# A change to a kernel

A Trainium2 kernel in Tile for eight cores. Each change is traced through the code before it is run; then its result is given, and at the end why.

## The reference

~~~python
import numpy as np
import jax
import jax.numpy as jnp
def _softmax(x, axis=-1):
    return jax.nn.softmax(x, axis=axis)
def _gelu(x):
    return jax.nn.gelu(x, approximate=True)
def _silu(x):
    return jax.nn.silu(x)
def _sigmoid(x):
    return jax.nn.sigmoid(x)
def _layernorm(x, axis=-1, eps=1e-05):
    m = jnp.mean(x, axis=axis, keepdims=True)
    v = jnp.var(x, axis=axis, keepdims=True)
    return (x - m) / jnp.sqrt(v + eps)
def _scatter_add(tgt, idx, src, axis=0):
    return tgt.at[idx].add(src)
def _segment_sum(src, seg, n):
    return jax.ops.segment_sum(src, seg, n)
kernel_name = 'mk_adaln_d1_jaxref_r4_cf851a'
def setup_float32(seed: int=0):
    np.random.seed(seed)
    _w = jnp.asarray
    def _L0_attn_setup():
        import jax, jax.numpy as jnp
        import numpy as np
        B, SQ, H = (2, 512, 512)
        NH = 16
        HN = H // NH
        key = jax.random.key(0)
        ks = jax.random.split(key, 6)
        query = jax.random.normal(ks[0], (B, SQ, H), dtype=jnp.float32)
        k_in = jax.random.normal(ks[1], (B, SQ, H), dtype=jnp.float32)
        v_in = jax.random.normal(ks[2], (B, SQ, H), dtype=jnp.float32)
        Wqkv = jax.random.normal(ks[3], (3 * H, H), dtype=jnp.float32) * (1.0 / np.sqrt(H))
        Wproj = jax.random.normal(ks[4], (H, H), dtype=jnp.float32) * (1.0 / np.sqrt(H))
        bproj = jnp.zeros((H,), dtype=jnp.float32)
        return {'query': query, 'key': k_in, 'value': v_in, 'Wqkv': Wqkv, 'Wproj': Wproj, 'bproj': bproj}
    _L0_attn_in = _L0_attn_setup()
    def _L0_ffn_setup():
        import jax, jax.numpy as jnp
        import numpy as np
        B, S, D, H = (4, 512, 512, 2048)
        def fwht(x):
            orig_shape = x.shape
            n = orig_shape[-1]
            x = x.reshape(-1, n)
            h = 1
            while h < n:
                xb = x.reshape(-1, n // (2 * h), 2, h)
                a = xb[:, :, 0, :]
                b = xb[:, :, 1, :]
                x = jnp.stack([a + b, a - b], axis=2).reshape(-1, n)
                h *= 2
            scale = jnp.asarray(1.0 / np.sqrt(n), dtype=x.dtype)
            return (x * scale).reshape(orig_shape)
        key = jax.random.key(0)
        kx, k1, k2, k3 = jax.random.split(key, 4)
        x = jax.random.normal(kx, (B, S, D), dtype=jnp.float32)
        W1 = jax.random.normal(k1, (H, D), dtype=jnp.float32) * (1.0 / np.sqrt(D))
        W2 = jax.random.normal(k2, (D, H), dtype=jnp.float32) * (1.0 / np.sqrt(H))
        W3 = jax.random.normal(k3, (H, D), dtype=jnp.float32) * (1.0 / np.sqrt(D))
        return {'x': x, 'W1': W1, 'W2': W2, 'W3': W3}
    _L0_ffn_in = _L0_ffn_setup()
    _L0_c = _w((lambda *s: np.random.randn(*s).astype(np.float32) * 0.05)(2, 512))
    _L0_wmod = _w((lambda *s: np.random.randn(*s).astype(np.float32) * 0.05)(512, 6 * 512) * 512 ** (-0.5))
    _d = {'L0_attn_query': _L0_attn_in['query'], 'L0_attn_key': _L0_attn_in['key'], 'L0_attn_value': _L0_attn_in['value'], 'L0_attn_Wqkv': _L0_attn_in['Wqkv'], 'L0_attn_Wproj': _L0_attn_in['Wproj'], 'L0_attn_bproj': _L0_attn_in['bproj'], 'L0_ffn_W1': _L0_ffn_in['W1'], 'L0_ffn_W2': _L0_ffn_in['W2'], 'L0_ffn_W3': _L0_ffn_in['W3'], 'L0_c': _L0_c, 'L0_wmod': _L0_wmod}
    _x0 = _d['L0_attn_query']
    _d['L0_attn_query'] = jax.random.normal(jax.random.fold_in(jax.random.key(0), 1), (2, 2048, 512), dtype=_x0.dtype)
    del _x0
    return _d
def reference_float32(L0_attn_query, L0_attn_key, L0_attn_value, L0_attn_Wqkv, L0_attn_Wproj, L0_attn_bproj, L0_ffn_W1, L0_ffn_W2, L0_ffn_W3, L0_c, L0_wmod):
    def _L0_attn_ref(query, key, value, Wqkv, Wproj, bproj):
        import jax, jax.numpy as jnp
        import numpy as np
        B, SQ, H = (2, 512, 512)
        NH = 16
        HN = H // NH
        b, sq, h = query.shape
        nh, hn = (NH, HN)
        norm = 1.0 / jnp.sqrt(jnp.asarray(hn, query.dtype))
        x = jnp.transpose(query, (1, 0, 2)).reshape(sq * b, h)
        mixed = x @ Wqkv.T
        mixed = mixed.reshape(sq, b, nh, 3, hn)
        q = mixed[..., 0, :]
        k = mixed[..., 1, :]
        v = mixed[..., 2, :]
        q = q.reshape(sq, b * nh, hn).transpose(1, 0, 2)
        k = k.reshape(sq, b * nh, hn).transpose(1, 0, 2)
        v = v.reshape(sq, b * nh, hn).transpose(1, 0, 2)
        attn = jnp.einsum('gqd,gkd->gqk', q, k) * norm
        attn = jax.nn.softmax(attn, axis=-1)
        ctx = jnp.einsum('gqk,gkd->gqd', attn, v)
        ctx = ctx.reshape(nh, b, sq, hn)
        ctx = jnp.transpose(ctx, (2, 1, 0, 3)).reshape(sq * b, h)
        out = ctx @ Wproj.T + bproj
        out = out.reshape(sq, b, h)
        return jnp.transpose(out, (1, 0, 2))
    def _L0_ffn_ref(x, W1, W2, W3):
        import jax, jax.numpy as jnp
        import numpy as np
        B, S, D, H = (4, 512, 512, 2048)
        def fwht(x):
            orig_shape = x.shape
            n = orig_shape[-1]
            x = x.reshape(-1, n)
            h = 1
            while h < n:
                xb = x.reshape(-1, n // (2 * h), 2, h)
                a = xb[:, :, 0, :]
                b = xb[:, :, 1, :]
                x = jnp.stack([a + b, a - b], axis=2).reshape(-1, n)
                h *= 2
            scale = jnp.asarray(1.0 / np.sqrt(n), dtype=x.dtype)
            return (x * scale).reshape(orig_shape)
        up_gate = jnp.einsum('bsd,hd->bsh', x, W1)
        up_lin = jnp.einsum('bsd,hd->bsh', x, W3)
        hidden = jax.nn.silu(up_gate) * up_lin
        hidden = fwht(hidden)
        out = jnp.einsum('bsh,dh->bsd', hidden, W2)
        return out
    x = L0_attn_query
    mod = (_silu(L0_c) @ L0_wmod).reshape(L0_c.shape[0], 6, 1, -1)
    sa, ca, ga, sb, cb, gb = (mod[:, 0], mod[:, 1], mod[:, 2], mod[:, 3], mod[:, 4], mod[:, 5])
    ga = (2 * (ga >= 0) - 1) * jnp.maximum(jnp.abs(ga), 0.25)
    gb = (2 * (gb >= 0) - 1) * jnp.maximum(jnp.abs(gb), 0.25)
    h = _layernorm(x, axis=-1) * (1 + ca) + sa
    x = x + ga * _L0_attn_ref(h, L0_attn_key, L0_attn_value, L0_attn_Wqkv, L0_attn_Wproj, L0_attn_bproj)
    h = _layernorm(x, axis=-1) * (1 + cb) + sb
    x = x + gb * _L0_ffn_ref(h, L0_ffn_W1, L0_ffn_W2, L0_ffn_W3)
    return x
_drawn_inputs = setup_float32
def setup_float32(seed=0):
    import zlib
    import numpy as np
    out = dict(_drawn_inputs(seed))
    spreads = {'L0_attn_bproj': (0.0, 1.191)}
    factors = {'L0_attn_Wqkv': 3.951, 'L0_attn_Wproj': 3.93}
    for name, (base, spread) in spreads.items():
        noise = np.random.default_rng([zlib.crc32(name.encode()), seed]).standard_normal(out[name].shape)
        drawn = base * np.exp(spread * noise) if base else spread * noise
        out[name] = jnp.asarray(drawn.astype(out[name].dtype))
    for name, factor in factors.items():
        out[name] = (out[name] * factor).astype(out[name].dtype)
    return out
def setup_inputs():
    return {k: jnp.asarray(v).astype(jnp.bfloat16) for k, v in setup_float32(0).items()}
def reference(**inputs):
    out = reference_float32(**{k: v.astype(jnp.float32) for k, v in inputs.items()})
    return jax.tree.map(lambda v: v.astype(jnp.bfloat16), out)
~~~

## The kernel

This version passes the check below. Parts that the changes do not touch are left out, as marked.

~~~python
import contextlib
import numpy as np
import ml_dtypes
import concourse.bass as bass
import concourse.tile as tile
from concourse import mybir
BF = mybir.dt.bfloat16
F32 = mybir.dt.float32
AF = mybir.ActivationFunctionType
ALU = mybir.AluOpType
ET = mybir.EngineType
GROUPS = [list(range(8))]
NORM = 1.0 / float(np.sqrt(32.0))
SHIFT = 62.0
EPS = 1e-5
PIECES = [(0, 64), (512, 64), (1024, 64), (1536, 64)]
PIECE_OF = [0, 0, 1, 1, 2, 2, 3, 3]
LAST_QC = (1, 3, 5, 7)
def input_shard_spec():
    eight = ("core_a", "core_b", "hbm")
    return {
        "L0_ffn_W1": (eight, None),
        "L0_ffn_W3": (eight, None),
        "L0_ffn_W2": (eight, None),
        "L0_attn_Wproj": (eight, None),
    }
def _hadamard(n):
    h = np.ones((1, 1), np.float32)
    while h.shape[0] < n:
        h = np.block([[h, h], [h, -h]])
    return h
def kernel(tc, ins, outs):
# ... lines 33 to 45 left out
    with contextlib.ExitStack() as st:
        const = st.enter_context(tc.sbuf_pool(name="const", bufs=1))
        work = st.enter_context(tc.sbuf_pool(name="work", bufs=2))
        ppool = st.enter_context(tc.sbuf_pool(name="ppool", bufs=2))
        psum = st.enter_context(tc.psum_pool(name="psum", bufs=1))
        pv = {}
        spool = [None, None]
        rot = [["MA", "MB"], 0]
        held = [None]
        def open_phase(name, banks):
            if spool[0] is not None:
                spool[1].close()
            spool[1] = contextlib.ExitStack()
            spool[0] = spool[1].enter_context(tc.psum_pool(name=name, bufs=1))
            rot[0] = banks
            rot[1] = 0
        slow = {}
        last = [None]
        now = [0]
        pending = {}
        def mtile(shape, dtype, name):
            banks = rot[0]
            order = [banks[(rot[1] + i) % len(banks)] for i in range(len(banks))]
            order = [t for t in order if t != held[0]]
            tag = next((t for t in order if slow.get(t, 0) <= now[0]), order[0])
            rot[1] = banks.index(tag) + 1
            last[0] = tag
            slow.pop(tag, None)
            if tag in pending:
                pending.pop(tag)()
            return (psum if tag == "MA" else spool[0]).tile(shape, dtype, name=name, tag=tag)
        def hold():
            held[0] = last[0]
        def release():
            held[0] = None
        st.callback(lambda: spool[1].close())
        open_phase("psA", ["MA", "MC"])
        xb = [const.tile([128, 8, 512], BF, name=f"xb{i}", tag="og", bufs=2) for i in range(2)]
        wm = [const.tile([128, 4, 512], BF, name=f"wm{i}", tag="fw", bufs=2) for i in range(2)]
        wmr = const.tile([128, 4, 256], BF, name="wmr")
        call = const.tile([12, 128], BF, name="call")
        ident = const.tile([128, 128], BF, name="ident")
        had = const.tile([128, 128], BF, name="had")
        bp = const.tile([1, 512], BF, name="bp")
        xr = const.tile([128, 4, 512], BF, name="xr")
        def load_x(eng, n0, n):
            eng.dma_start(
                out=xb[n0 // 8][:, n0 % 8 : n0 % 8 + n, :],
                in_=xf[bass.ds(b_own * 2048 + 128 * n0, 128 * n), :].rearrange("(n p) d -> p n d", p=128),
            )
# ... lines 96 to 104 left out
        WT = const.tile([128, 4, 4, 96], BF, name="WT")
# ... lines 106 to 111 left out
        mhalf = const.tile([128, 4], F32, name="mhalf")
        nc.vector.memset(mhalf[:], -0.5)
        Vaug = const.tile([128, 16, 4, 33], BF, name="Vaug")
        nc.vector.memset(Vaug[:, :, :, 32:33], 1.0)
        ones = const.tile([1, 128], BF, name="ones")
        nc.vector.memset(ones[:], 1.0)
        warm = const.tile([128, 512], BF, name="warm")
        nc.vector.memset(warm[:], 0.0)
        hT = const.tile([128, 4, 2048], BF, name="hT")
        mv = const.tile([128, 16, 2], F32, name="mv")
        KT = const.tile([128, 2048], BF, name="KT")
        QT = const.tile([128, 2048], BF, name="QT")
        WR = const.tile([128, 4, 3, 128], BF, name="WR")
        sT = const.tile([128, 12], BF, name="sT")
        msc = const.tile([128, 8], F32, name="msc")
        def pe_warm(n):
            wt = psum.tile([128, 512], F32, name="wt", tag="PV")
            for _ in range(n):
                nc.tensor.matmul(wt[:], warm[:, 0:128], warm[:], start=True, stop=True)
        xns = {}
        def ln_chunk(j):
            xc = xb[j // 2][:, 4 * (j % 2) : 4 * (j % 2) + 4, :]
            xn = work.tile([128, 4, 512], BF, name="xn")
            stt = work.tile([128, 4, 6], F32, name="stt")
            ve = work.tile([128, 4], F32, name="ve")
            rs = work.tile([128, 4], F32, name="rs")
# ... lines 138 to 152 left out
        def h_chunk(j, engs):
            xn = xns.pop(j)
            for c2 in range(2):
                T = mtile([128, 2, 512], BF, "T")
# ... lines 157 to 178 left out
        def mod_own():
            th = const.tile([12, 128], F32, name="th")
            nc.scalar.activation(out=th[:], in_=call[:], func=AF.Tanh, scale=0.5)
            sl = const.tile([12, 128], F32, name="sl")
            slb = const.tile([12, 128], BF, name="slb")
# ... lines 184 to 202 left out
        def reorder_w():
            for t, eng in ((1, nc.scalar), (0, nc.gpsimd), (2, nc.scalar)):
                o = WR[:, :, t, :].rearrange("p c (i d) -> p c i d", i=4)
                i = WT[:, :, :, 32 * t : 32 * t + 32]
                if eng is nc.scalar:
                    eng.copy(o, i)
                else:
                    eng.tensor_copy(o, i)
        W13s = const.tile([128, 2, 4, 256], BF, name="W13s")
        W2s = const.tile([128, 16, 64], BF, name="W2s")
        Wps = const.tile([128, 4, 64], BF, name="Wps")
        W13 = const.tile([128, 8, 2, 4, 256], BF, name="W13")
        W2g = const.tile([128, 8, 16, 64], BF, name="W2g")
        PM = const.tile([128, 8, 512], BF, name="PM")
        pms = const.tile([128, 512], BF, name="pms")
        ga = const.tile([128, 512], F32, name="ga")
        gb = const.tile([128, 512], F32, name="gb")
        cb1 = const.tile([128, 512], F32, name="cb1")
        sb = const.tile([128, 512], F32, name="sb")
        def broadcast(dst, src, pattern="R p f -> S p R f", stream=None):
            with tc.collective(replica_groups=GROUPS, shared_outs=[dst], sems=1, stream=stream) as cc:
                inc = cc.remote_dma_broadcast_einops(dst, src, remote_sem=cc.sems[0], repeat=pattern)
                cc.wait_inc(cc.sems[0], inc, acquire=[dst])
        def weights_load():
            nc.sync.dma_start_transpose(out=W2s[:], in_=ins["L0_ffn_W2"][:, :])
            nc.sync.dma_start_transpose(out=Wps[:], in_=ins["L0_attn_Wproj"][:, :])
            nc.sync.dma_start_transpose(out=W13s[:, 0], in_=ins["L0_ffn_W1"][:, :])
            nc.sync.dma_start_transpose(out=W13s[:, 1], in_=ins["L0_ffn_W3"][:, :])
            nc.sync.dma_start(out=had[:], in_=had_d[:, :])
            nc.sync.dma_start(
                out=wmr[:], in_=wmod[:, bass.ds(pid * 256 + 1024, 256)].rearrange("(k p) n -> p k n", p=128)
            )
            nc.sync.dma_start(out=bp[:], in_=ins["L0_attn_bproj"][:].unsqueeze(0))
            for p, (q0, T) in enumerate(PIECES):
                for b in range(2):
                    nc.sync.dma_start(out=xr[64 * b : 64 * b + T, p, :], in_=x[b, bass.ds(pid * T + q0, T), :])
        W2h = const.tile([128, 16, 64], BF, name="W2h")
        had16 = [None]
        def weights_gp():
            srep = const.tile([128, 4, 2, 64], BF, name="srep")
            cur = W2s
            for s in range(4):
                h = 1 << s
                nxt = const.tile([128, 16, 64], BF if s == 3 else F32, name=f"fw{s}", tag="fw", bufs=2)
                cv = cur[:].rearrange("p (a two h) d -> p a two h d", two=2, h=h)
                nv = nxt[:].rearrange("p (a two h) d -> p a two h d", two=2, h=h)
                nc.gpsimd.tensor_tensor(nv[:, :, 0], cv[:, :, 0], cv[:, :, 1], ALU.add)
                yield
                nc.gpsimd.tensor_tensor(nv[:, :, 1], cv[:, :, 0], cv[:, :, 1], ALU.subtract)
                yield
                cur = nxt
            had16[0] = (srep, cur)
            for k in range(4):
                nc.gpsimd.tensor_copy(srep[:, k, 0, :], sT[:, 4 + k : 5 + k].to_broadcast([128, 64]))
                nc.gpsimd.tensor_copy(srep[:, k, 1, :], sT[:, 8 + k : 9 + k].to_broadcast([128, 64]))
            nc.gpsimd.tensor_copy(pms[:, 0:256], Wps[:].rearrange("p a b -> p (a b)"))
            yield
        def weights_w13():
            broadcast(
                W13[:].rearrange("p r a b c -> p r (a b c)"), W13s[:].rearrange("p a b c -> p (a b c)")
            )
        def weights_pe():
            srep, cur = had16[0]
            ps_r = mtile([128, 256], F32, "ps_r")
            for k in range(4):
                nc.tensor.matmul(ps_r[:], srep[:, k, :, :], wmr[:, k, :], start=(k == 0), stop=(k == 3))
            nc.vector.tensor_copy(pms[:, 256:512], ps_r[:])
            yield ("c", 1024)
            for hh in range(2):
                ps_h = mtile([128, 8, 64], F32, "ps_h")
                nc.tensor.matmul(ps_h[:], had[:], cur[:, 8 * hh : 8 * hh + 8, :], start=True, stop=True)
                nc.vector.tensor_copy(W2h[:, 8 * hh : 8 * hh + 8, :], ps_h[:])
                yield ("c", 512)
            broadcast(PM[:], pms[:])
            broadcast(W2g[:].rearrange("p r a b -> p r (a b)"), W2h[:].rearrange("p a b -> p (a b)"))
        def weights_post():
            mods = PM[:, :, 256:512].rearrange("p (m h) f -> p m h f", h=2)
            def guard(dst, m):
                sg = work.tile([128, 512], F32, name="sg", tag="tA")
                d = dst[:].rearrange("p (h f) -> p h f", h=2)
                s_ = sg[:].rearrange("p (h f) -> p h f", h=2)
                nc.vector.tensor_scalar(s_, mods[:, m], 0.0, 0.5, op0=ALU.is_ge, op1=ALU.subtract)
                nc.vector.scalar_tensor_tensor(d, mods[:, m], -1.0, mods[:, m], op0=ALU.mult, op1=ALU.max)
                nc.vector.scalar_tensor_tensor(d, d, 0.25, s_, op0=ALU.max, op1=ALU.mult)
            guard(ga, 0)
            guard(gb, 3)
            nc.gpsimd.tensor_copy(sb[:].rearrange("p (h f) -> p h f", h=2), mods[:, 1])
            nc.gpsimd.tensor_scalar(
                cb1[:].rearrange("p (h f) -> p h f", h=2), mods[:, 2], 1.0, None, op0=ALU.add
            )
        def proj_t(t, j, dst):
            for ch in range(4):
                nc.tensor.matmul(
                    dst, WR[:, ch, t, :], hT[:, ch, 512 * j : 512 * j + 512], start=(ch == 0), stop=(ch == 3)
                )
        def k_chunk(j, dst, eng=None):
            proj_t(1, j, dst)
            if eng == "a":
                nc.scalar.copy(KT[:, 512 * j : 512 * j + 512], dst)
            else:
                nc.vector.tensor_copy(KT[:, 512 * j : 512 * j + 512], dst)
        def q_chunk(j, dst, eng=None):
            proj_t(0, j, dst)
            nc.vector.tensor_copy(QT[:, 512 * j : 512 * j + 512], dst)
        def v_chunk(j, dst, eng=None):
            for t in range(4):
                n = 4 * j + t
                for ch in range(4):
                    nc.tensor.matmul(
                        dst[:, 128 * t : 128 * t + 128],
                        hT[:, ch, 128 * n : 128 * n + 128],
                        WR[:, ch, 2, :],
                        start=(ch == 0),
                        stop=(ch == 3),
                    )
            o = Vaug[:, 4 * j : 4 * j + 4, :, 0:32]
            i = dst.rearrange("p (t h d) -> p t h d", t=4, h=4)
            if eng == "a":
                nc.scalar.copy(o, i)
            else:
                nc.vector.tensor_copy(o, i)
        hid = const.tile([128, 16, 128], BF, name="hid")
# ... lines 325 to 328 left out
        NA = 32
        NG = len(units) // 2
        groups = [units[2 * i : 2 * i + 2] for i in range(NG)]
        rstat = const.tile([128, 2, 8], F32, name="rstat")
        nc.vector.memset(rstat[:], 1.0)
        send = [const.tile([128, 8, 64], BF, name=f"send{J}") for J in range(4)]
        recv = [const.tile([128, 8, 64], BF, name=f"recv{J}") for J in range(4)]
        P_tiles = {}
        fillers = []
        urgent = []
        events = []
        S_tiles = {}
        def emit_qk(gs, nbuf):
            for g in gs:
                S_tiles[g] = spool[0].tile([128, 2, 512], F32, name="S", tag=f"S{g % nbuf}")
            for kk in range(2):
                for g in gs:
                    for u, (qc, ktp, h) in enumerate(groups[g]):
                        kt = 2 * ktp + kk
                        nc.tensor.matmul(
                            S_tiles[g][:, u, 256 * kk : 256 * kk + 256],
                            KT[32 * h : 32 * h + 32, 128 * kt : 128 * kt + 128],
                            QT[32 * h : 32 * h + 32, 256 * qc : 256 * qc + 256],
                            start=True,
                            stop=True,
                        )
        def emit_exp(g):
            P = ppool.tile([128, 2, 512], BF, name="P", bufs=5)
            nc.scalar.activation(out=P[:], in_=S_tiles.pop(g)[:], func=AF.Exp, scale=NORM, bias=-SHIFT)
            P_tiles[g] = P
        def emit_pv(g):
            P = P_tiles.pop(g)
            for u, (qc, ktp, h) in enumerate(groups[g]):
                if ktp == 0 and h == 0:
                    pool, tag = (spool[0], "MB") if qc == 1 else (psum, "PV")
                    pv[qc] = pool.tile([128, 2, 4, 33], F32, name="PV", tag=tag)
                for kk in range(2):
                    for qb in range(2):
                        kt = 2 * ktp + kk
                        nc.tensor.matmul(
                            pv[qc][:, qb, h, :],
                            P[:, u, 256 * kk + 128 * qb : 256 * kk + 128 * qb + 128],
                            Vaug[:, kt, h, :],
                            start=(kt == 0 and h == 0 and qb == 0),
                            stop=(kt == 15 and h == 3 and qb == 1),
                            skip_group_check=True,
                        )
                if ktp == 7 and h == 3:
                    finish_pv(qc)
                    events.append((NA if qc == 1 else now[0] + 1, finish_qc, qc))
                    if qc in LAST_QC:
                        events.append((now[0] + 6, start_ffn, PIECE_OF[qc]))
                    if qc in (2, 4):
                        urgent.append(q_filler(qc // 2 + 1))
        def start_ffn(p):
            urgent.append(ffn_a(p))
            fillers.append(ffn_b(p, now[0] + 6))
        norm_ctx = {}
        bad = const.tile([128, 16], BF, name="bad")
        bads = const.tile([128, 8, 16], BF, name="bads")
        flag = const.tile([1, 1], mybir.dt.int32, name="flag")
        def guard_send():
            nc.vector.tensor_scalar(bad[:, 0:8], rstat[:, 0, :], 1e30, None, op0=ALU.is_gt)
            nc.vector.tensor_scalar(bad[:, 8:16], rstat[:, 1, :], 1e-30, None, op0=ALU.is_lt)
            broadcast(bads[:], bad[:], stream="bad")
        def guard_flag():
            pb = mtile([1, 128], F32, "pb")
            nc.tensor.matmul(
                pb[:], Vaug[:, 0, 0, 32:33], bads[:].rearrange("p r f -> p (r f)"), start=True, stop=True
            )
            fm = work.tile([1, 1], F32, name="fm", bufs=1)
            nc.vector.tensor_reduce(fm[:], pb[:], axis=mybir.AxisListType.X, op=ALU.max)
            nc.vector.tensor_scalar(flag[:], fm[:], 1.0, None, op0=ALU.min)
        def exact_attention(qt):
            ctx = work.tile([128, 4, 32], BF, name="ctxs", tag="ctx")
            for h in range(4):
                r = slice(32 * h, 32 * h + 32)
                S = spool[0].tile([128, 2048], F32, name="SS", tag="SS")
# ... lines 407 to 414 left out
                mx = work.tile([128, 1], F32, name="mx", bufs=1)
                nc.vector.tensor_reduce(mx[:], S[:], axis=mybir.AxisListType.X, op=ALU.max)
                nb = work.tile([128, 1], F32, name="nb", bufs=1)
                nc.vector.tensor_scalar(nb[:], mx[:], -NORM, None, op0=ALU.mult)
                P = const.tile([128, 2048], BF, name="Ps", tag="og", bufs=2)
                nc.scalar.activation(out=P[:], in_=S[:], func=AF.Exp, scale=NORM, bias=nb[:])
                PT = const.tile([128, 16, 128], BF, name="PTs", tag="og", bufs=2)
                for k2 in range(2):
                    tp = spool[0].tile([128, 8, 128], BF, name="tps", tag="TT")
                    for k in range(8):
                        kt = 8 * k2 + k
                        nc.tensor.transpose(tp[:, k, :], P[:, 128 * kt : 128 * kt + 128], ident[:])
                    nc.vector.tensor_copy(PT[:, 8 * k2 : 8 * k2 + 8, :], tp[:])
                p = psum.tile([128, 33], F32, name="pvs", tag="PV")
                for kt in range(16):
                    nc.tensor.matmul(p[:], PT[:, kt, :], Vaug[:, kt, h, :], start=(kt == 0), stop=(kt == 15))
                rl = work.tile([128, 1], F32, name="rls", bufs=1)
                nc.vector.reciprocal(rl[:], p[:, 32:33])
                nc.vector.tensor_scalar(ctx[:, h, :], p[:, 0:32], rl[:], None, op0=ALU.mult)
            pt = mtile([128, 128], BF, "pts")
            nc.tensor.transpose(pt[:], ctx[:].rearrange("p h d -> p (h d)"), ident[:])
            s0 = 2 * (qt % 4)
            nc.vector.tensor_copy(send[qt // 4][:, s0 : s0 + 2, :].rearrange("p s t -> p (s t)"), pt[:])
        def finish_pv(qc):
            p = pv.pop(qc)
            rl = work.tile([128, 8], F32, name="rl")
            nc.vector.reciprocal(rl[:], p[:, :, :, 32].rearrange("p a b -> p (a b)"))
            ctx = work.tile([128, 2, 4, 32], BF, name="ctx")
            nc.vector.tensor_tensor(
                ctx[:].rearrange("p a b d -> p (a b) d"),
                p[:, :, :, 0:32].rearrange("p a b d -> p (a b) d"),
                rl[:].unsqueeze(2).to_broadcast([128, 8, 32]),
                ALU.mult,
            )
            nc.vector.tensor_tensor(rstat[:, 0, :], rstat[:, 0, :], rl[:], ALU.max)
            nc.vector.tensor_tensor(rstat[:, 1, :], rstat[:, 1, :], rl[:], ALU.min)
            norm_ctx[qc] = ctx
        def finish_qc(qc):
            ctx = norm_ctx.pop(qc)
            pt = psum.tile([128, 256], BF, name="pt", tag="PV")
            for qb in range(2):
                nc.tensor.transpose(
                    pt[:, 128 * qb : 128 * qb + 128], ctx[:, qb].rearrange("p h d -> p (h d)"), ident[:]
                )
            p = PIECE_OF[qc]
            nc.vector.tensor_copy(
                send[p][:, 4 * (qc % 2) : 4 * (qc % 2) + 4, :].rearrange("p s t -> p (s t)"), pt[:]
            )
            if qc in LAST_QC:
                exchange(p)
        def exchange(p):
            with tc.collective(replica_groups=GROUPS, shared_outs=[recv[p][:]], sems=1) as cc:
                inc = cc.remote_dma_broadcast_einops(
                    recv[p][:], send[p][:], remote_sem=cc.sems[0], rearrange="R p S f -> S p R f"
                )
                cc.wait_inc(cc.sems[0], inc, acquire=[recv[p][:]])
        x2s, h2s, ready_at = {}, {}, {}
        sides = []
        posts = []
        direct = [False]
        def ffn_a(J):
            t0 = work.tile([128, 512], F32, name="t0", tag="tA")
            x2 = work.tile([128, 512], F32, name="x2", bufs=3)
            m0 = mtile([128, 512], F32, "m0")
            for ch in range(4):
                nc.tensor.matmul(
                    m0[:],
                    recv[J][:, 2 * ch : 2 * ch + 2, :],
                    PM[:, :, 64 * ch : 64 * ch + 64],
                    start=(ch == 0),
                    stop=False,
                )
            nc.tensor.matmul(m0[:], ones[:], bp[:], start=False, stop=True)
            nc.vector.tensor_tensor(t0[:], m0[:], ga[:], ALU.mult)
            yield ("c", 2560)
            sides.append(ln2(J, t0, x2))
        def ln2(J, t0, x2):
            nc.vector.scalar_tensor_tensor(x2[:], t0[:], 2.0, xr[:, J, :], op0=ALU.mult, op1=ALU.add)
            s6 = work.tile([128, 6], F32, name="s6")
            m2 = work.tile([128, 2], F32, name="m2")
            nc.vector.bn_stats(s6[:], x2[:])
            nc.vector.bn_aggr(m2[:], s6[:])
            v2 = work.tile([128, 1], F32, name="v2")
            r2 = work.tile([128, 1], F32, name="r2")
            nc.vector.tensor_scalar(v2[:], m2[:, 1:2], EPS, None, op0=ALU.add)
            nc.gpsimd.tensor_tensor(r2[:], v2[:], mhalf[:, 0:1], ALU.pow)
            yield
            t1 = work.tile([128, 512], F32, name="t1", tag="tA")
            h2 = work.tile([128, 512], BF, name="h2", bufs=3)
            nc.vector.scalar_tensor_tensor(t1[:], x2[:], m2[:, 0:1], cb1[:], op0=ALU.subtract, op1=ALU.mult)
            nc.vector.scalar_tensor_tensor(h2[:], t1[:], r2[:], sb[:], op0=ALU.mult, op1=ALU.add)
            x2s[J], h2s[J] = x2, h2
            ready_at[J] = now[0]
            yield
        def ffn_b(J, slot):
            yield ("until", slot)
            while not direct[0] and (J not in h2s or now[0] <= ready_at[J]):
                yield ("wait", 1)
            x2, h2 = x2s.pop(J), h2s.pop(J)
            T = 64
            mt = mtile([128, 4, 128], BF, "mt")
            for ch in range(4):
                nc.tensor.transpose(mt[:, ch, :], h2[:, 128 * ch : 128 * ch + 128], ident[:])
            h2T = work.tile([128, 4, 128], BF, name="h2T")
            nc.vector.tensor_copy(h2T[:], mt[:])
            yield ("wait", 1)
            for i in range(8):
                m = mtile([128, 2, 2, 128], F32, "mgu")
                hold()
                for w in range(2):
                    for q in range(2):
                        for ch in range(4):
                            nc.tensor.matmul(
                                m[:, w, q, :],
                                W13[:, i, w, ch, 128 * q : 128 * q + 128],
                                h2T[:, ch, :],
                                start=(ch == 0),
                                stop=(ch == 3),
                            )
                        if w + q < 2:
                            yield ("c", 512)
                release()
                tt = work.tile([128, 2, 128], F32, name="tt", bufs=2)
                uu = work.tile([128, 2, 128], F32, name="uu", bufs=2)
                gu = m
                if not direct[0]:
                    gu = work.tile([128, 2, 2, 128], F32, name="gu", bufs=2)
                    nc.vector.tensor_copy(gu[:], m[:])
                def post(gu=gu, tt=tt, uu=uu, i=i):
                    nc.scalar.activation(out=tt[:], in_=gu[:, 0], func=AF.Tanh, scale=0.5)
                    yield
                    nc.vector.scalar_tensor_tensor(uu[:], tt[:], 1.0, gu[:, 0], op0=ALU.add, op1=ALU.mult)
                    nc.vector.tensor_tensor(hid[:, 2 * i : 2 * i + 2, :], uu[:], gu[:, 1], ALU.mult)
                if direct[0]:
                    for _ in post():
                        pass
                else:
                    posts.append(post())
                yield ("c", 512)
            t2 = work.tile([128, 512], F32, name="t2", tag="tA")
            ob = work.tile([128, 512], BF, name="ob")
            nh = 2 if J == 3 else 1
            for hf in range(nh):
                W = 512 // nh
                sl = slice(W * hf, W * hf + W)
                mo = mtile([128, W], F32, "mo")
                hold()
                for o in range(16):
                    nc.tensor.matmul(
                        mo[:],
                        hid[:, o, :],
                        W2g[:, 8 // nh * hf : 8 // nh * (hf + 1), o, :],
                        start=(o == 0),
                        stop=(o == 15),
                    )
                    if o < 15:
                        yield ("c", W)
                release()
                nc.vector.tensor_tensor(t2[:, sl], mo[:], gb[:, sl], ALU.mult)
                nc.vector.scalar_tensor_tensor(
                    ob[:, sl], t2[:, sl], 1.0 / float(np.sqrt(2048.0)), x2[:, sl], op0=ALU.mult, op1=ALU.add
                )
                g_ = const.tile([128, 8, W], BF, name="og", tag="og", bufs=2)
                broadcast(g_[:], ob[:, sl], stream=f"out{hf}")
                q0 = PIECES[J][0]
                for b in range(2):
                    (nc.sync if b == 0 or J < 3 else nc.scalar).dma_start(
                        out=out[b, q0 : q0 + 512, sl].rearrange("(R t) d -> t R d", R=8),
                        in_=g_[64 * b : 64 * b + 64, :, :],
                    )
                yield ("c", W)
        def chunk(j):
            yield from h_chunk(j, "vvvv")
            yield ("wait", 1)
            dst = mtile([128, 512], F32, "mk")
            k_chunk(j, dst[:])
            yield ("c", 2048)
            dst = mtile([128, 512], F32, "mv")
            v_chunk(j, dst[:])
            yield ("c", 2048)
        def q_filler(j):
            q_chunk(j, mtile([128, 512], F32, "mq")[:])
            yield ("c", 2048)
        with tc.manual_schedule(engines={ET.PE, ET.Activation, ET.DVE, ET.Pool}):
            credit = [0]
            blocked = [0]
            def drain(gen):
                for _ in gen:
                    pass
            def dummy(cols):
                w_ = mtile([128, 512], F32, "wd")
                while cols > 0:
                    nc.tensor.matmul(w_[:], warm[:, 0:128], warm[:], start=True, stop=True)
                    cols -= 512
            def advance(gens):
                for sd in list(gens):
                    if next(sd, 1) is not None:
                        gens.remove(sd)
            def fill(slot, budget, floor=0, mid=None):
                got = -credit[0]
                if mid is None:
                    advance(sides)
                while got < budget:
                    if mid is not None and got >= budget // 2:
                        mid()
                        mid = None
                        advance(sides)
                    queue = urgent if urgent and held[0] is None else fillers
                    if not queue or (queue is fillers and slot < blocked[0]):
                        break
                    try:
                        kind, v = next(queue[0])
                    except StopIteration:
                        queue.pop(0)
                        continue
                    if kind == "wait":
                        blocked[0] = slot + v
                    elif kind == "until":
                        blocked[0] = v
                    else:
                        got += v
                if mid is not None:
                    mid()
                    advance(sides)
                credit[0] = min(0, budget - got)
                if got + 256 <= floor and held[0] is None:
                    dummy(floor - got)
            def run_events():
                for e in sorted([e for e in events if e[0] <= now[0]], key=lambda e: e[0]):
                    events.remove(e)
                    e[1](e[2])
            def weave(gen, other):
                for v in gen:
                    for o in other:
                        next(o, None)
                    yield v
                drain(other[0])
            mo_ = mod_own()
# ... lines 653 to 663 left out
            l1 = ln_chunk(1)
            for i, _ in enumerate(h_chunk(0, "avav")):
                if i % 2:
                    pe_warm(3 * i - 1)
                    next(l1, None)
                    next(l1, None)
            S0 = spool[0].tile([128, 2, 512], F32, name="S0", tag="S0")
            S1 = spool[0].tile([128, 2, 512], F32, name="S1", tag="S1")
            k_chunk(0, mtile([128, 512], F32, "mk")[:], "a")
            q_chunk(0, S0[:, 0, :])
            v_chunk(0, S1[:, 0, :], "a")
            weights_load()
            drain(l1)
            wg = weights_gp()
            cur = None
            for g in range(NA + 2):
                now[0] = g
                if g < NA and g % 8 == 0:
                    for f in fillers:
                        drain(f)
                    fillers.clear()
                    j = g // 8 + 1
                    if j < 3:
                        fillers.append(weave(chunk(j), [ln_chunk(j + 1), wg]))
                    elif j == 3:
                        drain(wg)
                        weights_w13()
                        fillers.append(chunk(j))
                    else:
                        fillers.append(weights_pe())
                        fillers.append(q_filler(1))
                if g < NA:
                    emit_qk([g], 2)
                    emit_exp(g)
                if g >= 2:
                    emit_pv(g - 2)
                if g < NA:
                    run_events()
                if 2 <= g < NA:
                    fill(g, 1000)
            for f in fillers:
                drain(f)
            fillers.clear()
            open_phase("psB", ["MA"])
            for g in range(NA, NG + 2, 2):
                now[0] = g
                if g == NA + 4:
                    weights_post()
                if g < NG:
                    emit_qk([g, g + 1], 3)
                    emit_exp(g)
                    ready = list(posts)
                    advance(ready)
                    emit_exp(g + 1)
                    fill(g, 2048, 1024, run_events)
                    for po in ready:
                        drain(po)
                        posts.remove(po)
                if g > NA:
                    emit_pv(g - 2)
                    emit_pv(g - 1)
            for po in posts:
                drain(po)
            posts.clear()
            direct[0] = True
            open_phase("psC", ["MA", "X0", "X1", "X2", "X3", "X4", "X5"])
            assert [e[1] for e in sorted(events, key=lambda e: e[0])] == [finish_qc, start_ffn]
            finish_qc(7)
            guard_send()
            rest = urgent + fillers
            work_left = (v for f in rest for v in f)
            def run_left(cols):
                got = 0
                for kind, v in work_left:
                    now[0] += 3
                    got += v if kind == "c" else 0
                    if got > cols:
                        break
            for sd in sides:
# ... lines 743 to 752 left out
            for i, (kind, v) in enumerate(fin):
                now[0] += 3
                if kind == "wait":
                    dummy(512 * 2)
                if i == 12:
                    guard_flag()
        spool[1].close()
        spool[0] = None
        unsafe = nc.values_load(flag[0:1, 0:1], min_val=0, max_val=1)
        with tc.If(unsafe == 1):
# ... lines 763 to 778 left out
~~~

## The check

Each version is built for the chip and then run in the instruction-level simulator with its race detector on. The run must end, and the outputs must be finite and agree with the reference within bounds. A version can fail by a data race, a semaphore race, a deadlock, NaN or inf, wrong values, a read of memory that it has not written, or a refusal by the build. The simulator fills memory that was never written with NaN and refuses most reads of bytes that still belong to an earlier tile. Tile gives a tile its slot at its first write; tiles of one tag take their slots in the order in which the code first writes them, while other ready work may be reordered; a deadlock over slots is found when the kernel is built.

## Change 1, to the kernel above

~~~diff
--- before.py
+++ after.py
@@ -79,6 +79,10 @@
         def release():
             held[0] = None
         st.callback(lambda: spool[1].close())
+        score = contextlib.ExitStack()
+        st.callback(score.close)
+        spsum = score.enter_context(tc.psum_pool(name="psS", bufs=1))
+        Sq = [spsum.tile([128, 2, 512], F32, name=f"Sq{i}", tag=f"S{i}") for i in range(2)]
         open_phase("psA", ["MA", "MC"])
         xb = [const.tile([128, 8, 512], BF, name=f"xb{i}", tag="og", bufs=2) for i in range(2)]
         wm = [const.tile([128, 4, 512], BF, name=f"wm{i}", tag="fw", bufs=2) for i in range(2)]
@@ -295,6 +299,15 @@
                 nc.tensor.matmul(
                     dst, WR[:, ch, t, :], hT[:, ch, 512 * j : 512 * j + 512], start=(ch == 0), stop=(ch == 3)
                 )
+        def proj_steps(t, j, dst):
+            hold()
+            for ch in range(4):
+                nc.tensor.matmul(
+                    dst, WR[:, ch, t, :], hT[:, ch, 512 * j : 512 * j + 512], start=(ch == 0), stop=(ch == 3)
+                )
+                if ch < 3:
+                    yield ("c", 512)
+            release()
         def k_chunk(j, dst, eng=None):
             proj_t(1, j, dst)
             if eng == "a":
@@ -340,7 +353,8 @@
         S_tiles = {}
         def emit_qk(gs, nbuf):
             for g in gs:
-                S_tiles[g] = spool[0].tile([128, 2, 512], F32, name="S", tag=f"S{g % nbuf}")
+                i = (g - (NA if nbuf == 3 else 0)) % nbuf
+                S_tiles[g] = (spsum if i < 2 else spool[0]).tile([128, 2, 512], F32, name="S", tag=f"S{i}")
             for kk in range(2):
                 for g in gs:
                     for u, (qc, ktp, h) in enumerate(groups[g]):
@@ -468,6 +482,11 @@
                     recv[p][:], send[p][:], remote_sem=cc.sems[0], rearrange="R p S f -> S p R f"
                 )
                 cc.wait_inc(cc.sems[0], inc, acquire=[recv[p][:]])
+        def dummy(cols):
+            w_ = mtile([128, 512], F32, "wd")
+            while cols > 0:
+                nc.tensor.matmul(w_[:], warm[:, 0:128], warm[:], start=True, stop=True)
+                cols -= 512
         x2s, h2s, ready_at = {}, {}, {}
         sides = []
         posts = []
@@ -484,9 +503,13 @@
                     start=(ch == 0),
                     stop=False,
                 )
+                if ch == 0:
+                    hold()
+                yield ("c", 512)
+            release()
             nc.tensor.matmul(m0[:], ones[:], bp[:], start=False, stop=True)
             nc.vector.tensor_tensor(t0[:], m0[:], ga[:], ALU.mult)
-            yield ("c", 2560)
+            yield ("c", 512)
             sides.append(ln2(J, t0, x2))
         def ln2(J, t0, x2):
             nc.vector.scalar_tensor_tensor(x2[:], t0[:], 2.0, xr[:, J, :], op0=ALU.mult, op1=ALU.add)
@@ -508,16 +531,20 @@
             yield
         def ffn_b(J, slot):
             yield ("until", slot)
-            while not direct[0] and (J not in h2s or now[0] <= ready_at[J]):
+            while not direct[0] and (J not in h2s or now[0] <= ready_at[J] + 2):
                 yield ("wait", 1)
             x2, h2 = x2s.pop(J), h2s.pop(J)
-            T = 64
+            if not direct[0]:
+                dummy(1024)
+                yield ("c", 1024)
             mt = mtile([128, 4, 128], BF, "mt")
             for ch in range(4):
                 nc.tensor.transpose(mt[:, ch, :], h2[:, 128 * ch : 128 * ch + 128], ident[:])
             h2T = work.tile([128, 4, 128], BF, name="h2T")
             nc.vector.tensor_copy(h2T[:], mt[:])
+            yield ("c", 512)
             yield ("wait", 1)
+            gu = None
             for i in range(8):
                 m = mtile([128, 2, 2, 128], F32, "mgu")
                 hold()
@@ -534,17 +561,25 @@
                         if w + q < 2:
                             yield ("c", 512)
                 release()
-                tt = work.tile([128, 2, 128], F32, name="tt", bufs=2)
-                uu = work.tile([128, 2, 128], F32, name="uu", bufs=2)
-                gu = m
-                if not direct[0]:
-                    gu = work.tile([128, 2, 2, 128], F32, name="gu", bufs=2)
-                    nc.vector.tensor_copy(gu[:], m[:])
-                def post(gu=gu, tt=tt, uu=uu, i=i):
-                    nc.scalar.activation(out=tt[:], in_=gu[:, 0], func=AF.Tanh, scale=0.5)
+                if direct[0]:
+                    n, gate, up = 2, m[:, 0], m[:, 1]
+                else:
+                    if gu is None:
+                        gu = work.tile([128, 2, 4, 128], F32, name="gu", bufs=2)
+                    lo = 2 * (i % 2)
+                    nc.vector.tensor_copy(gu[:, :, lo : lo + 2, :], m[:])
+                    if i % 2 == 0 and i < 7:
+                        yield ("c", 512)
+                        continue
+                    n, gate, up = 4, gu[:, 0], gu[:, 1]
+                    gu = None
+                def post(n=n, gate=gate, up=up, o=2 * i + 2 - n):
+                    tt = work.tile([128, 4, 128], F32, name="tt", bufs=1)
+                    uu = work.tile([128, 4, 128], F32, name="uu", bufs=1)
+                    nc.scalar.activation(out=tt[:, 0:n], in_=gate, func=AF.Tanh, scale=0.5)
                     yield
-                    nc.vector.scalar_tensor_tensor(uu[:], tt[:], 1.0, gu[:, 0], op0=ALU.add, op1=ALU.mult)
-                    nc.vector.tensor_tensor(hid[:, 2 * i : 2 * i + 2, :], uu[:], gu[:, 1], ALU.mult)
+                    nc.vector.scalar_tensor_tensor(uu[:, 0:n], tt[:, 0:n], 1.0, gate, op0=ALU.add, op1=ALU.mult)
+                    nc.vector.tensor_tensor(hid[:, o : o + n, :], uu[:, 0:n], up, ALU.mult)
                 if direct[0]:
                     for _ in post():
                         pass
@@ -593,19 +628,17 @@
             v_chunk(j, dst[:])
             yield ("c", 2048)
         def q_filler(j):
-            q_chunk(j, mtile([128, 512], F32, "mq")[:])
-            yield ("c", 2048)
+            dst = mtile([128, 512], F32, "mq")
+            yield from proj_steps(0, j, dst[:])
+            nc.vector.tensor_copy(QT[:, 512 * j : 512 * j + 512], dst[:])
+            yield ("c", 512)
         with tc.manual_schedule(engines={ET.PE, ET.Activation, ET.DVE, ET.Pool}):
             credit = [0]
             blocked = [0]
+            holder = [fillers]
             def drain(gen):
                 for _ in gen:
                     pass
-            def dummy(cols):
-                w_ = mtile([128, 512], F32, "wd")
-                while cols > 0:
-                    nc.tensor.matmul(w_[:], warm[:, 0:128], warm[:], start=True, stop=True)
-                    cols -= 512
             def advance(gens):
                 for sd in list(gens):
                     if next(sd, 1) is not None:
@@ -619,7 +652,8 @@
                         mid()
                         mid = None
                         advance(sides)
-                    queue = urgent if urgent and held[0] is None else fillers
+                    queue = holder[0] if held[0] is not None else (urgent or fillers)
+                    holder[0] = queue
                     if not queue or (queue is fillers and slot < blocked[0]):
                         break
                     try:
@@ -667,18 +701,16 @@
                     pe_warm(3 * i - 1)
                     next(l1, None)
                     next(l1, None)
-            S0 = spool[0].tile([128, 2, 512], F32, name="S0", tag="S0")
-            S1 = spool[0].tile([128, 2, 512], F32, name="S1", tag="S1")
             k_chunk(0, mtile([128, 512], F32, "mk")[:], "a")
-            q_chunk(0, S0[:, 0, :])
-            v_chunk(0, S1[:, 0, :], "a")
+            q_chunk(0, Sq[0][:, 0, :])
+            v_chunk(0, Sq[1][:, 0, :], "a")
             weights_load()
             drain(l1)
             wg = weights_gp()
             cur = None
-            for g in range(NA + 2):
+            for g in range(NA):
                 now[0] = g
-                if g < NA and g % 8 == 0:
+                if g % 8 == 0:
                     for f in fillers:
                         drain(f)
                     fillers.clear()
@@ -692,25 +724,28 @@
                     else:
                         fillers.append(weights_pe())
                         fillers.append(q_filler(1))
-                if g < NA:
-                    emit_qk([g], 2)
-                    emit_exp(g)
+                emit_qk([g], 2)
+                emit_exp(g)
                 if g >= 2:
                     emit_pv(g - 2)
-                if g < NA:
-                    run_events()
-                if 2 <= g < NA:
+                run_events()
+                if g >= 2:
                     fill(g, 1000)
             for f in fillers:
                 drain(f)
             fillers.clear()
+            for g in (NA, NA + 1):
+                now[0] = g
+                emit_qk([g], 3)
+                emit_pv(g - 2)
             open_phase("psB", ["MA"])
             for g in range(NA, NG + 2, 2):
                 now[0] = g
                 if g == NA + 4:
                     weights_post()
                 if g < NG:
-                    emit_qk([g, g + 1], 3)
+                    if g > NA:
+                        emit_qk([g, g + 1], 3)
                     emit_exp(g)
                     ready = list(posts)
                     advance(ready)
@@ -726,6 +761,9 @@
                 drain(po)
             posts.clear()
             direct[0] = True
+            spool[1].close()
+            spool[0] = None
+            score.close()
             open_phase("psC", ["MA", "X0", "X1", "X2", "X3", "X4", "X5"])
             assert [e[1] for e in sorted(events, key=lambda e: e[0])] == [finish_qc, start_ffn]
             finish_qc(7)
~~~

### Trace

1. Hunks in order.
   - Pool `psS` (tags S0, S1, two banks each), with `Sq[0..1]` made there.
   - `proj_steps`: one projection split at each `ch`, under `hold()`.
   - `emit_qk`: slot index restarts at NA; S0/S1 come from `spsum`, S2 from the phase pool.
   - `dummy` moved up.
   - `ffn_a`: yields after each `ch`, with `hold`.
   - `ffn_b`: later readiness, dummy columns, an extra yield; `gu` is now [128,2,4,128] and filled by two trips of `i`; `tt`/`uu` are [128,4,128] with bufs=1.
   - `q_filler` uses `proj_steps`; `holder` picks the queue in `fill`.
   - `Sq` replaces S0/S1 at the start; QK 32 and 33 are issued before psB opens.
   - Before psC, the phase pool and then `score` close.

2. PSUM banks. psA: PV 1, MA 1, S0+S1 4, MC 1, MB 1, total 8. psB: PV, MA, S0+S1 4, S2 2, total 8. psC after `score.close()`: PV, MA, X0..X5, total 8. Pools close innermost first. The later `score.close` callback finds an empty stack. The sums close.

3. Score slots. g=30 uses S0 and g=31 uses S1. QK 32 gives i=0 (S0) and follows exp(30); QK 33 gives i=1. Then 34 takes S2, 35 S0, 36 S1, 37 S2. QK 35 needs exp(32), issued in trip 32. P tiles 32..35 are four of `bufs=5`. QK 32 reads the QT chunk of `q_filler(1)`, which `drain(f)` finishes first. No cycle here.

4. Can `mtile` meet an empty list in psB, where only "MA" exists? `order[0]` would fail while MA is held. `queue = holder[0] if held[0] is not None` returns to the list whose head holds the bank, lists are only appended to, and the dummy in `fill` tests `held[0] is None`. Closed.

5. Can `tt` with one buffer block ACT? Two posts in one `ready` would put the second Tanh ahead of the first's DVE reads. Posts lie two mgu trips (4096 columns) apart, a fill takes at most 2048, and `ready` is drained each trip. At most one is live, so bufs=1 suffices.

6. Legality and space. `gu[:, 0]` is [128,4,128] F32 in SBUF, legal for ACT and DVE. `work` grows by 4 KiB: gu +4, tt and uu unchanged in total. The full SBUF total is not formed here.

7. Pair indices. For odd i outside direct mode, n=4 and o=2i-2: i=1 writes hid 0..3, i=3 4..7, i=5 8..11, i=7 12..15. In direct mode n=2 and o=2i. Both are right if a pair is not split by a mode change.

8. Can `direct[0] = True` fall between an even trip and its odd trip? After an even trip the code yields `("c", 512)` and continues, with `gu` half full and no post. If direct is then true, the odd trip takes `n, gate, up = 2, m[:, 0], m[:, 1]`, covering only its own two blocks. The half in `gu` is never read. The place of suspension decides it, so the fills are counted.

9. psB fills run at g=32,34,...,126, each 2048 columns. The assignment of units is in left-out lines; qc 2..7 in sequence, 16 groups each, fits `NG`, the q fillers and the closing assert. The first 32 groups end with qc 1 in group 31, in the natural order.
   - PV(31) at now=33 puts `start_ffn(0)` at 39, run at g=40. `ffn_a(0)` takes g=42 (4 yields) and 512 of g=44. ln2 steps at 44 and 46, so ready_at=46 and g=48 waits.
   - g=50: `q_filler(2)`, 2048. g=52: dummy 1024, transposes 512, wait. mgu i=0..7 at g=54..68, four yields of 512 each. mo at 70..76.

10. Piece 1. qc 3 ends in trip 64, so `start_ffn(1)` runs at 70 while mo holds MA; `ffn_a(1)` at 78 and 80. ln2 steps at 80 and 82. `q_filler(3)` takes 82. At 84, `now[0] <= ready_at[J] + 2` waits. g=86: dummy and transposes. mgu at 88..102.

11. Piece 2. qc 5 ends in trip 96; `start_ffn(2)` runs at 102. `ffn_a(2)` takes 104 and 512 of 106. mo of piece 1: o=0..2 at 106, 3..6 at 108, 7..10 at 110, 11..14 at 112, o=15 at 114 (512). ln2(2) is ready at 108. The rest of 114: dummy 1024, transposes 512, total 2048. At 116 the generator yields wait. mgu: i=0 at 118, i=1 at 120, i=2 at 122, i=3 at 124, i=4 at 126. Trip 128 has no fill, because `if g < NG` is false.

12. The generator of piece 2 therefore stops after i=4: `gu[:, :, 0:2, :]` written, no post. `for po in posts: drain(po)` has nothing for it. Then `direct[0] = True`. i=5 writes hid[10:12], i=6 hid[12:14], i=7 hid[14:16]. hid[8:10] keeps what piece 1's post for i=5 wrote, and the `mo` loop multiplies all 16 blocks with W2g. Those bytes were written earlier in the same tile `hid`, so neither NaN nor an unwritten read arises.

13. Sensitivity. If piece 0 began one trip earlier, piece 2 would stop after i=3 and the pair would be whole. The unit order behind this is unseen, though PV(31) carrying (1, 7, 3) is the natural reading.

14. Remaining places. The closing lines that drive `ffn_a(3)` are partly left out; a `hold` there against a leftover `ffn_b(2)` cannot be settled. `guard_flag` at i==12 only moves earlier relative to the work, as the generator gains yields. `Sq` is written by projections before its copies read it.

15. Weighing. No build fault or race is shown. The split pair at the psB to psC switch is deterministic, in the Python order of emission: two of sixteen hidden blocks of piece 2 are stale, a quarter of the output rows, scaled by a gate of at least 0.25. Forecast: finite but wrong values.

Verdict before the run: it gives wrong values (chance of passing: 20 in 100).

### Result

The version gave wrong values.

~~~text
AssertionError: relative error 2.010005e-02 > 2e-2
assert 0.020100048151559555 < 0.02
~~~

## Trying a fix

Step 12 found it. The error 2.010005e-02 against 2e-2 fits stale `hid[8:10]` in piece 2 only. The odd trip's `if direct[0]:` abandons the half-filled `gu`. The repair must finish any pair already begun, wherever the mode change falls.

~~~diff
--- before.py
+++ after.py
@@ -562,5 +562,5 @@
                             yield ("c", 512)
                 release()
-                if direct[0]:
+                if direct[0] and gu is None:
                     n, gate, up = 2, m[:, 0], m[:, 1]
                 else:
~~~

With `gu` half full, i=5 now copies its blocks beside those of i=4, sets n=4 and o=8, and the direct branch runs the post at once, writing `hid[8:12]`. Later trips find `gu` empty and take the direct path. No tile or byte is added, and posts were drained, so one `tt` suffices. The narrow excess over the bound fits a small stale share, but the base error is unknown; the left-out closing lines remain a lesser risk. Chance of passing: 87 in 100.

The patched version passed the check.

The run confirms that the one changed line brings the values within bounds; the patched version was not run on a chip. It cures the fault: a pair begun before the switch is finished whatever the trip. It gives up nothing of the change, for only an odd trip that finds `gu` half full takes the other branch. The run names no rows or trip, so the exact trip still rests on the left-out unit order.

## Why change 1 failed

The rule comes from the code: a trip that leaves by `continue` without a post owes its half to the next trip, so that trip has to be chosen by what `gu` holds and not by `direct[0]` alone. The kernel before the change made one post per trip, so no pair existed to split. A chip would be harmed too, because the emitted instructions themselves omit the write of the split pair's first half, `hid[8:10]` by the count of the trace.

The trace in hindsight. The forecast was right, and by the true cause. Steps 8 and 12 decided it, and the recount of steps 9 to 12 agrees: eight mgu trips of 2048 columns, and i=4 at g=126.

Step 4 is false in "lists are only appended to": `queue.pop(0)` drops finished generators and `fillers.clear()` empties a list. The holding head is not finished, so its conclusion stands.

Step 9 guessed the unit order from left-out lines; the patched version supports a split pair but not the exact trip. Step 14 left open a `hold` in the left-out closing lines. The patched version's pass settles that for the simulator only.

To carry over. When a change makes a generator carry half-finished work across yields, check every mode switch that can occur while it is suspended, and that the new mode's branch still consumes the carried half.
